# A change to a kernel

A Trainium2 kernel in raw Bass. Each change is traced through the code before it is run; then its result is given, and at the end why.

## The inputs

From the reference program:

~~~python
kernel_name = 'mk_adaln_ffn_d2_seqx_r8_23f270'
~~~

The reference program's inputs, by name, type and shape:

~~~text
x: float32 [2, 512, 128]
cond_1024: float32 [2, 128]
mask_Bx1x1xS_ff0: float32 [2, 1, 1, 512]
L0_cond_c_attn_w: float32 [128, 384]
L0_cond_c_attn_b: float32 [384]
L0_cond_c_proj_w: float32 [128, 128]
L0_cond_c_proj_b: float32 [128]
L0_cond_uk_w: float32 [128, 128]
L0_cond_uk_b: float32 [128]
L0_cond_uv_w: float32 [128, 128]
L0_cond_uv_b: float32 [128]
L0_ffn_expert_tokens: float32 [8, 128]
L0_ffn_W1: float32 [8, 128, 512]
L0_ffn_b1: float32 [8, 512]
L0_ffn_W2: float32 [8, 512, 512]
L0_ffn_b2: float32 [8, 512]
L0_ffn_W3: float32 [8, 512, 128]
L0_ffn_b3: float32 [8, 128]
L1_cond_weight: float32 [1, 128, 128, 1]
L1_ffn_gate_w: float32 [128, 8]
L1_ffn_c_fc: float32 [8, 128, 512]
L1_ffn_fc_bias: float32 [8, 1, 512]
L1_ffn_c_proj: float32 [8, 512, 128]
L1_ffn_proj_bias: float32 [8, 1, 128]
~~~

## The kernel

This version passes the check below. Parts that the changes do not touch are left out, as marked.

~~~python
from contextlib import ExitStack
import concourse.bass as bass
from concourse import mybir
ALU = mybir.AluOpType
ACT = mybir.ActivationFunctionType
F32 = mybir.dt.float32
BF16 = mybir.dt.bfloat16
F16 = mybir.dt.float16
I32 = mybir.dt.int32
U32 = mybir.dt.uint32
AX_X = mybir.AxisListType.X
P = 128
B, S, D = 2, 512, 128
R = S // P
H, HD = 16, 8
G = 4
NG = H // G
KC = S // P
E = 8
HID = 512
HC = HID // P
# ... lines 22 to 30 left out
IMG = 32
LEAD = 7
GATHERED = 3
SLOTS0 = B * S
NB = (2 * B * S + E * (P - 1) + LEAD) // P
CAP = int(1.25 * B * S * 2 / E)
CT = -(-CAP // P)
LAST = CAP - (CT - 1) * P
# ... lines 39 to 41 left out
IN_UP = 16.0
W_UP = 128.0
DOWN = 1.0 / (IN_UP * W_UP)
PRODUCTS = ((0, 0), (0, 1), (1, 0))
W_TILES = HC * HC + 2 * HC
PAIRS = E // 2
# ... lines 48 to 55 stand in the diff
    3 * E * HC + 5, 3 * E * HC + 5 + E)
N_ROWS = ROW_IMG + B
# ... lines 58 to 63 left out
UNITS = score_units()
# ... lines 65 to 68 left out
def build(nc, x, cond, mask, attn_w, attn_b, proj_w, proj_b, uk_w, uk_b, uv_w, uv_b,
          et, W1, b1, W2, b2, W3, b3, l1w, gate_w, c_fc, fc_b, c_proj, pr_b, out):
    ctx = ExitStack()
    with ctx:
        def dram(name, shape, dt):
            return nc.dram_tensor(name, shape, dt).ap()
        def sem(name):
            return ctx.enter_context(nc.semaphore(name))
        q_rows_d = [dram(f"q_rows{b}", (ROWS, H, S), BF16) for b in range(B)]
# ... lines 78 to 86 stand in the diff
            early = sb("early", [P, 4, H, 32], F32, pre)
            hsel, place, onec, vplace = (early[:, n] for n in range(4))
            k32 = sb("k32", [P, B, IMG + S], F32, pre)
            xT = sb("xT", [P, B, S], F32, pre)
            q32 = sb("q32", [P, B, S], F32, pre)
# ... lines 92 to 103 left out
        zeros = w2_sb[HC - 1][1][:, 2 * 2 * HID:]
        w1_all = [sb(f"w1_sb{q}", [P, E * HID], F16) for q in range(2)]
        w1_sb = [[w1_all[q][:, m * E * P:(m + 1) * E * P] for q in range(2)] for m in range(HC)]
        w_ring = [sb(f"w_ring{n}", [P, E * P]) for n in range(W_RING)]
        x_sb = sb("x_sb", [P, B, R, D])
        sent = sb("sent", [P, B, 2, R, D + 1])
        ident = sb("ident", [P, P])
# ... lines 111 to 118 left out
        iota_e = sb("iota_e", [P, R, E])
        base0 = sb("base0", [P, E])
# ... lines 121 to 131 stand in the diff
        oh = sb("oh", [P, 2, B, R, E])
        ohsum = sb("ohsum", [P, B, R, E])
        cnt = sb("cnt", [P, 2, B, E])
        cntb = sb("cntb", [P, 2, B, E], BF16)
        rank = sb("rank", [P, 2, B, R, E])
# ... lines 137 to 145 stand in the diff
        sel = sb("sel", [P, B, R, E])
        slot_no = sb("slot_no", [P, CAP], F16)
# ... lines 148 to 187 left out
        prb_sb = sb("prb_sb", [P, E, D])
        back = sb("back", [P, 2, B, R, D])
        early0 = back[:, :, :, :, :].rearrange("p k b r d -> p (k b r d)").bitcast(F16)
        onehot0 = early0[:, 0:GATHERED * B * R * P].rearrange("p (i q n) -> p i q n", i=GATHERED, q=B * R)
        xg_lead = early0[:, GATHERED * B * R * P:GATHERED * (B * R * P + 2 * D + 2)].rearrange(
# ... lines 193 to 199 stand in the diff
            xgT = sb("xgT", [P, 2, 2, P], F16, f0)
            h32 = sb("h32", [P, 2, HID], F32, f0)
            z32 = sb("z32", [P, HID], F32, f0)
# ... lines 203 to 220 stand in the diff
        (x_in, rows_in, wqkv_in, uk_in, cond_in, mask_in, misc_in, b3_in, w_hi, w_lo, l1w_in,
         zero_out, zero0_out) = sems(
            "x_in rows_in wqkv_in uk_in cond_in mask_in misc_in b3_in w_hi w_lo l1w_in "
            "zero_out zero0_out")
        w_in = [sem(f"w_in{n}") for n in range(W_RING)]
        pool_step, dve_step, act_step, ident_ready, consts, zeroed = sems(
            "pool_step dve_step act_step ident_ready consts zeroed")
        (xT_done, xT_ready, cols_done, cols_ready, img_done, qkv_done, qkv_ready, hi_ready,
         mid_ready, parts_ready, v_done, v_ready, simg_done, simg_ready, vimg_done, vimg_ready,
         var_ready, sqrt_ready, wc_ready, wcT_done, wcT_ready, mask_ready, kbd_ready, vplace_ready) = sems(
# ... lines 231 to 233 left out
        rows_out = [sem(f"rows_out{n}") for n in range(2 * B)]
        fill_ready, filled, trimmed, masked, wqk_ready, own_ready = sems(
            "fill_ready filled trimmed masked wqk_ready own_ready")
        a_done, a_used, m_parts, s_done, exp_done, cut_ready, pv_done, o_ready, cnt_ready, slot_ready, tab_ready = sems(
            "a_done a_used m_parts s_done exp_done cut_ready pv_done o_ready cnt_ready slot_ready tab_ready")
        qk_in = [sem(f"qk_in{n}") for n in range(SLOTS)]
        max_in = [sem(f"max_in{n}") for n in range(SLOTS)]
        sent0, tx_done, xgT_ready, mm1_done, gelu1_done, h1_ready, mm2_done, gelu2_done, h2_ready, \
            mm3_done, y_ready = sems(
                "sent0 tx_done xgT_ready mm1_done gelu1_done h1_ready mm2_done gelu2_done h2_ready "
                "mm3_done y_ready")
        hi1_ready, hi2_ready, z_copied, tz_done = sems("hi1_ready hi2_ready z_copied tz_done")
        xg_in = [sem(f"xg_in{n}") for n in range(2)]
# ... lines 247 to 263 stand in the diff
            def step(ins):
                nonlocal steps
                steps += 1
                ins.then_inc(stepped, 1)
                eng.wait_ge(stepped, steps)
# ... lines 269 to 292 left out
        def merged(one, two):
            at = sorted([(i / len(one), 0, p) for i, p in enumerate(one)]
# ... lines 295 to 298 left out
        for n in range(groups + LAG):
            first = a_pieces(n) if n < groups + 1 else []
            if n == groups:
                first = first + tail(0)
# ... lines 303 to 308 left out
        def bank(n):
            return pair[n // 2][:, n % 2, :] if n < 4 else single[n - 4][:, :]
        FC_BANKS = (2, 3, 6, 7)
        XC_BANKS = ((0, 1), (4, 5))
# ... lines 313 to 323 left out
        def table(eng, row, first, n):
            _, values = nc.values_load_multi_w_load_instructions(
# ... lines 326 to 346 left out
        def _(sp):
# ... lines 348 to 368 left out
            def store_parts(b):
                for i in range(2):
                    n = 2 * b + i
                    rows = (k_rows_d if i else q_rows_d)[b].rearrange("(c d) h t -> (d h) c t", d=HD)
                    width = IMG + S if i else S
# ... lines 374 to 423 left out
            def load_block(i, first):
                s = i % 2
                sp.wait_ge(xgT_ready, i - 1)
                sp.dma_start(xg[:, s], x0_d[bass.ds(first, P), :]
                             ).then_inc(xg_in[s], 16)
            def collect(src, signals):
                by_token = src[1:FREE1].rearrange("(k b p r) d -> k b p r d", k=2, b=B, r=R)
                for b in range(B):
                    for k in range(2):
                        sp.dma_start(back[:, k, b], by_token[k, b]).then_inc(signals[b], 16)
            sp.wait_ge(a_done, a_at[("on", B - 1, R - 1)] + 1)
            sp.dma_start(b3_sb[:, :], b3.rearrange("e d -> (e d)").partition_broadcast(P)).then_inc(b3_in, 16)
            sp.wait_ge(a_used, len(a_order))
            sp.wait_ge(sent0, 16 * B * R * 2)
            for i in range(GATHERED, GATHERED + 2):
                load_block(i, i * SLOTS0)
            for i in range(GATHERED):
                sp.dma_start(xg_lead[:, i, :], x0_d[i * SLOTS0:i * SLOTS0 + P, :]).then_inc(lead_in, 16)
            for i in range(GATHERED + 2, LEAD):
                load_block(i, i * SLOTS0)
            sp.wait_ge(tab_ready, 1)
            for i in range(LEAD, NB):
                load_block(i, *table(mybir.EngineType.SP, 1, i, 1))
# ... lines 447 to 467 stand in the diff
                sp.dma_start(out[b].rearrange("(p r) d -> p r d", r=R), x_sb[:, b]).then_inc(out_sent, 16)
            sp.wait_ge(out_sent, 16 * B)
        @block.gpsimd
        def _(pool):
# ... lines 472 to 477 left out
            pool.affine_select(out=ident[:, :], in_=ident[:, :], compare_op=ALU.not_equal, fill=1.0, base=0,
                               pattern=[[-1, P]], channel_multiplier=1).then_inc(ident_ready, 1)
            for t, v in ((identb, 0.0), (identh, 0.0), (causal_a, 0.0), (tri, 1.0),
                         (onesb, 1.0), (hmask, 1.0)):
                last = pool.memset(t[:, :], v)
            pool.memset(zero_row[:, :], 0.0)
            step(pool.memset(early[:, 0:3], 0.0))
            pool.affine_select(out=identb[:, :], in_=identb[:, :], compare_op=ALU.not_equal, fill=1.0,
                               base=0, pattern=[[-1, P]], channel_multiplier=1)
            pool.affine_select(out=identh[:, :], in_=identh[:, :], compare_op=ALU.not_equal, fill=1.0,
                               base=0, pattern=[[-1, P]], channel_multiplier=1)
            pool.affine_select(out=causal_a[:, :], in_=causal_a[:, :], compare_op=ALU.is_ge, fill=MASKED,
                               base=0, pattern=[[-1, P]], channel_multiplier=1)
            pool.affine_select(out=tri[:, :], in_=tri[:, :], compare_op=ALU.is_ge, fill=0.0, base=-1,
                               pattern=[[1, P]], channel_multiplier=-1)
            step(pool.affine_select(out=hmask[:, :], in_=hmask[:, :], compare_op=ALU.is_ge, fill=0.0,
                                    base=0, pattern=[[-HD, H]], channel_multiplier=1))
            step(pool.affine_select(out=hmask[:, :], in_=hmask[:, :], compare_op=ALU.is_ge, fill=0.0,
                                    base=HD - 1, pattern=[[HD, H]], channel_multiplier=-1))
# ... lines 497 to 502 left out
            any_f = {"allow_small_or_imprecise_dtypes": True}
            pool.iota(slot_no[:, :], [[1, CAP]], base=1, channel_multiplier=0, **any_f)
            pool.iota(iota_e[:, :, :], [[0, R], [1, E]], base=0, channel_multiplier=0, **any_f)
            pool.iota(base0[:, :], [[SLOTS0, E]], base=0, channel_multiplier=0, **any_f)
            step(pool.iota(tcut[:, :, :], [[0, E], [P, SLOTS0 // P]], base=0, channel_multiplier=0, **any_f))
            pool.memset(tcut[:, 0:LEAD, 0], float(2 * B * S))
# ... lines 509 to 518 stand in the diff
            step(pool.tensor_copy(mpart[:, 1, :], mres[:, :]))
            pool.tensor_tensor(mpart[:, 2, :], mres[:, :], mpart[:, 1, :], ALU.subtract).then_inc(mask_ready, 1)
# ... lines 521 to 533 left out
            def cut(n, k):
                v, w = s_index(n, k), p_index(n, k)
                kc, heads, _ = UNITS[k - 1]
                width = S - kc * P
                probs = p_ring[:, w % P_RING, 0:heads * width].rearrange("p (h t) -> p h t", h=heads)[:, :, 0:P]
                pool.wait_ge(exp_done, v + 1)
                pool.affine_select(out=probs, in_=probs, compare_op=ALU.is_ge, fill=0.0, base=0,
                                   pattern=[[0, heads], [1, P]], channel_multiplier=-1).then_inc(cut_ready, 1)
            for piece in schedule:
                if piece[0] != "s" or piece[2] == 0:
                    continue
                _, n, k = piece
                for tile in range(W_RING, W3_FIRST):
                    if load_at[tile - W_RING] == s_index(n, k):
                        load_weights(tile)
                        if tile < W_RING + N_CLEAR0:
                            pool.dma_start(x0_clear[tile - W_RING], zeros[:, 0:run].rearrange("p (o c) -> p o c", o=1)
                                           .broadcast_to([P, x0_clear.shape[2], run])).then_inc(zero0_out, 16)
                cut(n, k)
            def dispatch(b, k, slots, dst, signal):
                for r in range(R):
                    row = sent[:, b, k, r, :]
                    pool.indirect_dma_start(
                        dst, bass.IndirectOffsetOnAxis(ap=slots[:, k, b, r:r + 1], axis=0),
                        row.bitcast(F16) if dst is x0_d else row, None).then_inc(signal, 16)
            for n in range(W3_FIRST, LAST_PAIR):
                load_weights(n)
            pool.wait_ge(zero_out, 16 * N_CLEAR)
# ... lines 562 to 572 left out
            for i in range(NB):
                if i + LAST_PAIR + 2 < W_TILES:
                    load_weights(i + LAST_PAIR + 2)
                if LEAD <= i < LEAD + E // 2:
                    two = slice(2 * (i - LEAD), 2 * (i - LEAD) + 2)
# ... lines 578 to 583 stand in the diff
                                   ).then_inc(l1w_in, 16)
                if i:
# ... lines 586 to 588 left out
                pool.wait_ge(y_ready, i + 1)
                ids = id_now[:, i % 2:i % 2 + 1] if i >= GATHERED - 1 else xg_lead[:, i, 2 * D:].bitcast(I32)
# ... lines 591 to 613 stand in the diff
            act.dma_start(uk_sb, uk_w).then_inc(uk_in, 16)
            act.dma_start(uv_sb, uv_w).then_inc(uk_in, 16)
            act.wait_ge(fill_ready, 1)
            for t, col in ((qr, 1), (kr, 2)):
                flat = t[:, :, :, :].rearrange("p s j t -> p (s j t)").bitcast(F32)
                act.activation(flat, fill[:, 0:1].broadcast_to([P, flat.shape[1]]), ACT.Identity,
                               bias=fill[:, col:col + 1]).then_inc(filled, 1)
                if col == 1:
                    act.wait_ge(wqkv_in, 16)
                    act.copy(wqk[:, :, :].rearrange("p i (d h) -> p i d h", h=H),
                             wqkv[:, 0:2 * D].rearrange("p (i h d) -> p i d h", i=2, d=HD)).then_inc(wqk_ready, 1)
                    act.wait_ge(rows_in, 16 * 9)
# ... lines 626 to 639 stand in the diff
                src = k32[:, b, :] if i else q32[:, b, :]
                act.wait_ge(qkv_ready, n + 1)
                act.copy(part[:, n, 0, 0:w], src).then_inc(hi_ready, 1)
                act.wait_ge(mid_ready, n + 1)
                act.copy(part[:, n, 1, 0:w], res[:, i, 0:w]).then_inc(act_step, 1)
            act.wait_ge(var_ready, 1)
            act.activation(nrm[:, :, 2], nrm[:, :, 1], ACT.Sqrt).then_inc(sqrt_ready, 1)
            def high_part(n):
                act.wait_ge(w_in[n % W_RING], 16 * (n // W_RING + 1))
                act.activation(w_tile(n)[1][0], w_ring[n % W_RING][:, :], ACT.Copy, scale=W_UP).then_inc(w_hi, 1)
# ... lines 650 to 652 left out
            for piece in schedule:
                if piece[0] != "s":
                    continue
                _, n, k = piece
# ... lines 657 to 669 left out
                kc, heads, _ = UNITS[k - 1]
                width = heads * (S - kc * P)
# ... lines 672 to 710 left out
            for e in range(E):
                act.activation(fc16[0][:, e], fc_sb[:, e], ACT.Copy, scale=W_UP)
                act.activation(cp16[0][:, e], cp_sb[:, e].rearrange("p c d -> p (c d)"), ACT.Copy, scale=W_UP
                               ).then_inc(fc_hi, 1)
            for b in range(B):
# ... lines 716 to 734 stand in the diff
                        act.wait_ge(hT_ready, 2 * e - 1 + c // 2)
                    act.activation(h1_32[:, c, :], bank(FC_BANKS[c])[:, 0:CAP], ACT.Gelu,
                                   bias=cols[:, ROW_FC + e * HC + c:ROW_FC + e * HC + c + 1], scale=DOWN
                                   ).then_inc(hid_done, 1)
                    if c % 2:
                        act.wait_ge(hid_done, e * HC + c + 1)
                        if e >= 2:
                            act.wait_ge(z_done, e - 1)
                        act.activation(hT[:, e % 2, 0, c - 1:c + 1, :], h1_32[:, c - 1:c + 1, :], ACT.Copy,
                                       scale=IN_UP).then_inc(hT_hi, 1)
            act.wait_ge(p_ready, 1)
            for b in range(B):
                act.wait_ge(back1_in[b], 32)
                for r in range(R):
                    ins = act.activation(back[:, 1, b, r, :], back[:, 1, b, r, :], ACT.Copy,
                                         scale=p_sb[:, 1, b, r:r + 1])
                ins.then_inc(weighted, 1)
        @block.tensor
        def _(pe):
            mm, tr = pe.matmul, pe.transpose
# ... lines 755 to 810 left out
            def score(n, t, hp):
# ... lines 812 to 816 left out
                for i in range(2):
                    j = 2 * hp + i
                    to = a_bank(("score", n, t, hp))[:, i, :]
# ... lines 820 to 997 left out
            def logits(b):
                pe.wait_ge(xcT_ready, b + 1)
# ... lines 1000 to 1002 left out
                ins.then_inc(lg_done, 1)
            for b in range(B):
                for r in range(R):
                    pe.wait_ge(x1_ready, b * R + r + 1)
                    ins = mm(bank(XC_BANKS[b][1])[:, r * D:(r + 1) * D], x_sb[:, b, r, :], wcT_sb[:, b, :],
                             start=True, stop=True)
                ins.then_inc(xcT_done, 1)
                for r in range(R):
                    ins = mm(bank(XC_BANKS[b][0])[:, r * D:(r + 1) * D], wcT_sb[:, b, :], x_sb[:, b, r, :],
                             start=True, stop=True)
                ins.then_inc(xc_done, 1)
                logits(b)
            c1 = cntb[:, :, :, :].rearrange("p k b e -> p (k b) e")
# ... lines 1016 to 1027 stand in the diff
                    if e:
                        pe.wait_ge(bank_read, e)
                    for q in range(B * R):
                        pe.wait_ge(onehot_ready, e * B * R + q + 1)
                        b, r = divmod(q, R)
# ... lines 1033 to 1044 stand in the diff
                pe.wait_ge(tgT_ready, e + 1)
                for c in range(HC):
                    n = e * HC + c
                    if e:
                        pe.wait_ge(hid_done, n - HC + 1)
                    for i, (wq, xq) in enumerate(PRODUCTS):
                        ins = mm(bank(FC_BANKS[c])[:, 0:CAP], fc16[wq][:, e, c * P:(c + 1) * P],
                                 tgT[:, e % 2, xq, :], start=(i == 0), stop=(i == len(PRODUCTS) - 1))
                    ins.then_inc(fc_done, 1)
            def project(e):
# ... lines 1055 to 1082 stand in the diff
            tt, ts, copy = dve.tensor_tensor, dve.tensor_scalar, dve.tensor_copy
            dve.memset(zeros[:, :], 0.0).then_inc(zeroed, 1)
# ... lines 1085 to 1094 left out
            copy(uvT, bank(2)[:, 2 * P:3 * P]).then_inc(cols_ready, 1)
# ... lines 1096 to 1407 left out
            def split_weights(e):
                dve.wait_ge(fc_hi, e + 1)
                for raw, (hi, lo) in ((fc_sb[:, e], fc16), (cp_sb[:, e].rearrange("p c d -> p (c d)"), cp16)):
                    ins = dve.scalar_tensor_tensor(out=lo[:, e], in0=raw, scalar=W_UP, in1=hi[:, e],
                                                   op0=ALU.mult, op1=ALU.subtract)
                ins.then_inc(fc_lo, 1)
# ... lines 1414 to 1416 left out
            for b in range(B):
                dve.wait_ge(back_in[b], 32)
                step(tt(back[:, 0, b], back[:, 0, b], back[:, 1, b], ALU.add))
                for r in range(R):
# ... lines 1421 to 1429 stand in the diff
                choose(b)
# ... lines 1431 to 1468 stand in the diff
                for q in range(B * R):
                    b, r = divmod(q, R)
                    ts(onehot[e % 2][:, q, :], slot_no[:, :], sel[:, b, r, e:e + 1], None, ALU.is_equal
                       ).then_inc(onehot_ready, 1)
            def copy_low(e):
                dve.wait_ge(early_done, 2 * e + 2)
                dve.wait_ge(tgT_hi, e + 1)
# ... lines 1476 to 1490 stand in the diff
                                         ).then_inc(tgT_ready, 1)
            def split_h(e):
                for half in range(2):
                    mine = slice(2 * half, 2 * half + 2)
                    dve.wait_ge(hT_hi, 2 * e + half + 1)
                    dve.scalar_tensor_tensor(out=hT[:, e % 2, 1, mine, :], in0=h1_32[:, mine, :], scalar=IN_UP,
                                             in1=hT[:, e % 2, 0, mine, :], op0=ALU.mult, op1=ALU.subtract
# ... lines 1498 to 1513 stand in the diff
            for b in range(B):
                dve.wait_ge(xc_hi, b + 1)
                dve.scalar_tensor_tensor(out=xc16[1][:, b].rearrange("p (r d) -> p r d", d=D),
# ... lines 1517 to 1551 stand in the diff
                for r in range(R):
                    ins = dve.scalar_tensor_tensor(out=x_sb[:, b, r, :], in0=back[:, 0, b, r, :],
                                                   scalar=p_sb[:, 0, b, r:r + 1], in1=x_sb[:, b, r, :],
                                                   op0=ALU.mult, op1=ALU.add)
                step(ins)
                dve.wait_ge(weighted, b + 1)
                tt(x_sb[:, b], x_sb[:, b], back[:, 1, b], ALU.add).then_inc(r_ready, 1)
# ... lines 1559 to 1575 left out
    for i, (shape, dtype) in enumerate(_OUTS):
# ... lines 1577 to 1581 left out
~~~

## The check

Each version is built for the chip and then run in the instruction-level simulator with its race detector on. The run must end, and the outputs must be finite and agree with the reference within bounds. A version can fail by a data race, a semaphore race, a deadlock, NaN or inf, wrong values, a read of memory that it has not written, or a refusal by the build. The simulator fills memory that was never written with NaN and refuses most reads of bytes that still belong to an earlier tile. The race detector takes semaphore waits and drains, with what follows from them, as order. Queue order serves between TensorE's matmuls and transposes, except in the row-tile case below; on another engine it does not order a compute instruction's write after an earlier compute instruction's read, whatever the distance. It also counts as data races, when nothing orders them, two engines on one PSUM bank and 32-partition quadrant, reads included; two matmuls from different row tiles of one tiling mode into one bank and quadrant; and two Pool instructions in which different Q7 cores both read or both write the same 16 partitions, the cores being counted from each operand's start partition. A wait on an engine's compute instruction covers its earlier compute instructions. Most reads of SBUF or PSUM bytes last written under another tensor's name are refused, padding included.

## Change 1, to the kernel above

~~~diff
--- before.py
+++ after.py
@@ -48,8 +48,11 @@
 W3_FIRST = HC + (PAIRS - 1) * HC
 LAST_PAIR = W3_FIRST + HC
 W_RING = 4
-DUMP1 = E * CAP
-EARLY = 3
+CHUNKS = E * CAP // P
+PER_PAIR = CHUNKS // PAIRS
+assert CHUNKS * P == E * CAP and PER_PAIR * PAIRS == CHUNKS and E * CAP % (2 * P) == 0
+DROPPED = 4 * CHUNKS * P
+EARLY = 4
 PREPARED = 5
 ROW_B1, ROW_B2, ROW_FC, ROW_QK, ROW_UK, ROW_PROJ, ROW_UV, ROW_ET, ROW_IMG = (
     0, E * HC, 2 * E * HC, 3 * E * HC, 3 * E * HC + 2, 3 * E * HC + 3, 3 * E * HC + 4,
@@ -78,9 +81,9 @@
         k_rows_d = [dram(f"k_rows{b}", (ROWS, H, IMG + S), BF16) for b in range(B)]
         FREE1 = 1 + 2 * B * S
         x0_d = dram("x0_slots", (E * SLOTS0, 2 * D + 2), F16)
-        x1_d = dram("x1_slots", (DUMP1 + 2 * B * S, D + 1), F32)
+        xc_d = dram("xc_rows", (1 + B * S, D), F32)
         y0_d = dram("y0_rows", (FREE1, D), F32)
-        y1_d = dram("y1_rows", (FREE1 + E * CT * P, D), F32)
+        y1_d = dram("y1_rows", (FREE1 + CHUNKS * P, D), F32)
         def sb(name, shape, dt=F32, stack=ctx):
             return stack.enter_context(nc.sbuf_tensor(name, shape, dt))
         with ExitStack() as pre:
@@ -121,11 +124,7 @@
         tcut = sb("tcut", [1, E, SLOTS0 // P])
         bidx = sb("bidx", [1, NB, E])
         warm = sb("warm", [P, 2])
-        dump = sb("dump", [P, 2 * B * R])
-        rank_d = sb("rank_d", [P, 2, B, R])
         lg = sb("lg", [P, B, R, E])
-        free_row = sb("free_row", [P, E, CT])
-        is_free = sb("is_free", [P, CT])
         top_v = sb("top_v", [P, B, R, 8])
         top_i = sb("top_i", [P, B, R, 8], U32)
         top_f = sb("top_f", [P, B, R, 8])
@@ -137,9 +136,7 @@
         pick = sb("pick", [P, 2, B, R, E])
         slot_f = sb("slot_f", [P, 2, B, R])
         rank_f = sb("rank_f", [P, 2, B, R])
-        keep = sb("keep", [P, 2, B, R])
         slot0 = sb("slot0", [P, 2, B, R], I32)
-        slot1 = sb("slot1", [P, 2, B, R], I32)
         p_sb = sb("p_sb", [P, 2, B, R])
         dl = sb("dl", [P, B, R])
         th = sb("th", [P, B, R])
@@ -193,7 +190,17 @@
             "p (i n) -> p i n", i=GATHERED)
         id_all = sb("id_all", [P, NB], I32)
         id_now = sb("id_now", [P, 2], I32)
-        id1 = sb("id1", [P, E, CT], I32)
+        token_id = sb("token_id", [P, 2, B, R])
+        chunk_no = sb("chunk_no", [P, CHUNKS])
+        free_row = sb("free_row", [P, CHUNKS])
+        is_free = sb("is_free", [P, CHUNKS])
+        is_second = sb("is_second", [P, CHUNKS])
+        id1 = sb("id1", [P, CHUNKS], I32)
+        row1 = sb("row1", [P, CHUNKS], I32)
+        lost = sb("lost", [P, 2, B, R])
+        slot1 = sb("slot1", [P, 2, B, R], I32)
+        at_chunk = sb("at_chunk", [P, 2, 2 * B * R], I32)
+        at_chunk_f = sb("at_chunk_f", [P, 2, 2 * B * R])
         xcT = sb("xcT", [P, B, R, P])
         with ExitStack() as f0:
             xg = sb("xg", [P, 2, 2 * D + 2], F16, f0)
@@ -203,18 +210,25 @@
             h1 = sb("h1", [P, 2, 2, HID], F16, f0)
             h2 = sb("h2", [P, 2, 2, HID], F16, f0)
             y_sb = sb("y_sb", [P, 2, D], F32, f0)
-        tg = sb("tg", [P, 2, CT, D + 1])
+        tg = sb("tg", [P, (E - EARLY) // 2, PER_PAIR, D])
         tgT = sb("tgT", [P, 2, 2, CAP], F16)
         hT = sb("hT", [P, 2, 2, HC, CAP], F16)
-        z_sb = [sb(f"z_sb{n}", [P, CT, D]) for n in range(2)]
-        z_sb += [w1_sb[n][1].bitcast(F32)[:, 0:CT * D].rearrange("p (c d) -> p c d", c=CT) for n in range(2)]
+        z_sb = [w1_all[n // 3][:, :].bitcast(F32)[:, n % 3 * PER_PAIR * D:(n % 3 + 1) * PER_PAIR * D]
+                .rearrange("p (c d) -> p c d", c=PER_PAIR) for n in range(PAIRS)]
+        within16 = w_ring[0][:, :].bitcast(F16)[:, 0:2 * B * R * P].rearrange("p (n w) -> p n w", w=P)
+        chunk16 = w_ring[1][:, :].bitcast(F16)[:, 0:2 * B * R * CHUNKS].rearrange("p (n c) -> p n c", c=CHUNKS)
+        def own_chunks(e):
+            first = 0 if e % 2 == 0 else CAP // P
+            last = CT - 1 if e % 2 == 0 else 0
+            return [(first + t, 0, P, t * P) if e % 2 == 0 else (first + t, 0, P, t * P - (P - LAST))
+                    for t in range(CT) if t != last] + [
+                    (first + last, 0 if e % 2 == 0 else P - LAST, LAST if e % 2 == 0 else P,
+                     last * P)]
         fc16, cp16 = ([t[:, :].rearrange("p (e n) -> p e n", e=E) for t in w2_sb[k]] for k in range(2))
         onehot = [t[:, 0:B * R * CAP].rearrange("p (q n) -> p q n", q=B * R)
                   for t in (w2_sb[2][1], w2_sb[3][1])]
         xc16 = [w2_sb[3][0][:, q * B * R * D:(q + 1) * B * R * D].rearrange("p (b n) -> p b n", b=B)
                 for q in range(2)]
-        tg_early = [w1_sb[e][0].bitcast(F32)[:, 0:CT * (D + 1)].rearrange("p (c d) -> p c d", c=CT)
-                    for e in range(EARLY)]
         h1_32 = w2_sb[2][0][:, :].bitcast(F32)[:, 0:HC * CAP].rearrange("p (c n) -> p c n", c=HC)
         def sems(names):
             return [sem(n) for n in names.split()]
@@ -247,17 +261,17 @@
         lead_in, marked, id_copied = sems("lead_in marked id_copied")
         y_out = [sem(f"y_out{n}") for n in range(2)]
         back_in = [sem(f"back_in{n}") for n in range(B)]
-        x1_ready, xc_done, xc_ready, xcT_done, xcT_ready, lg_done, cnt1_ready, rank1_done, slot1_ready, dl_ready, \
-            th_ready, sent1 = sems(
-                "x1_ready xc_done xc_ready xcT_done xcT_ready lg_done cnt1_ready rank1_done slot1_ready dl_ready "
-                "th_ready sent1")
+        x1_ready, xc_done, xc_ready, xcT_done, xcT_ready, lg_done, cnt1_ready, rank1_done, dl_ready, th_ready, \
+            xc_out, split_slots, id_done, id1_ready, row1_ready = sems(
+                "x1_ready xc_done xc_ready xcT_done xcT_ready lg_done cnt1_ready rank1_done dl_ready th_ready "
+                "xc_out split_slots id_done id1_ready row1_ready")
         fc_hi, fc_lo, hid_done, hT_hi = sems("fc_hi fc_lo hid_done hT_hi")
-        xc_hi, xc_lo, onehot_ready, early_done, tgT_hi, early_in, id_ready, p_ready, weighted = sems(
-            "xc_hi xc_lo onehot_ready early_done tgT_hi early_in id_ready p_ready weighted")
+        xc_hi, xc_lo, onehot_ready, early_done, tgT_hi, p_ready, weighted = sems(
+            "xc_hi xc_lo onehot_ready early_done tgT_hi p_ready weighted")
         tt_done, tgT_ready, fc_done, hT_ready, z_done, z_ready, r_ready, out_sent = sems(
             "tt_done tgT_ready fc_done hT_ready z_done z_ready r_ready out_sent")
-        tg_in = [sem(f"tg_in{n}") for n in range(2)]
-        z_out = [sem(f"z_out{n}") for n in range(4)]
+        tg_in = [sem(f"tg_in{n}") for n in range(E - EARLY)]
+        z_out = sem("z_out")
         back1_in = [sem(f"back1_in{n}") for n in range(B)]
         def stepper(eng, stepped):
             steps = 0
@@ -447,21 +461,11 @@
             for s in range(2):
                 sp.wait_ge(y_out[s], 16 * ((NB - s + 1) // 2))
             collect(y0_d, back_in)
-            def load_expert(e, to, signal):
-                if e >= EARLY + 2:
-                    sp.wait_ge(tgT_ready, e - 1)
-                whole = e * CAP + (CT - 1) * P
-                sp.dma_start(to[:, 0:CT - 1], x1_d[e * CAP:whole, :]
-                             .rearrange("(c p) d -> p c d", p=P)).then_inc(signal, 16)
-                sp.dma_start(to[0:LAST, CT - 1], x1_d[whole:whole + LAST, :]).then_inc(signal, 16)
-            sp.wait_ge(sent1, 16 * B * R * 2)
-            for e in (EARLY, EARLY + 1, *range(EARLY), *range(EARLY + 2, E)):
-                if e < EARLY:
-                    load_expert(e, tg_early[e], early_in)
-                else:
-                    load_expert(e, tg[:, e % 2], tg_in[e % 2])
-            for s in range(4):
-                sp.wait_ge(z_out[s], 16 * CT * (E // 4))
+            for b in range(B):
+                sp.wait_ge(xc_ready, b + 1)
+                sp.dma_start(xc_d[1 + b * S:1 + (b + 1) * S].rearrange("(p r) d -> p r d", r=R),
+                             sent[:, b, 0, :, 0:D]).then_inc(xc_out, 16)
+            sp.wait_ge(z_out, 16 * CHUNKS)
             collect(y1_d, back1_in)
             for b in range(B):
                 sp.wait_ge(r_ready, b + 1)
@@ -509,10 +513,9 @@
             pool.iota(bidx[:, :, :], [[1, NB], [0, E]], base=-LEAD, channel_multiplier=0, **any_f)
             for b in range(B):
                 for k in range(2):
-                    pool.iota(sent[:, b, k].bitcast(I32)[:, :, D], [[1, R]], base=1 + (k * B + b) * S,
-                              channel_multiplier=R)
-            pool.iota(free_row[:, :, :], [[CT * P, E], [P, CT]], base=FREE1, channel_multiplier=1, **any_f)
-            pool.iota(dump[:, :], [[P, 2 * B * R]], base=DUMP1, channel_multiplier=1, **any_f).then_inc(consts, 1)
+                    last = pool.iota(sent[:, b, k].bitcast(I32)[:, :, D], [[1, R]], base=1 + (k * B + b) * S,
+                                     channel_multiplier=R)
+            last.then_inc(consts, 1)
             pool.wait_ge(mask_in, 16)
             step(pool.tensor_copy(mpart[:, 0, :], mask_sb[:, :]))
             step(pool.tensor_tensor(mres[:, :], mask_sb[:, :], mpart[:, 0, :], ALU.subtract))
@@ -578,6 +581,12 @@
                     pool.dma_start(fc_sb[:, two, :], c_fc[two].rearrange("e p n -> p e n")).then_inc(l1w_in, 16)
                     pool.dma_start(cp_sb[:, two], c_proj[two].rearrange("e (c p) n -> p e c n", p=P)
                                    ).then_inc(l1w_in, 16)
+                if i == LEAD + E // 2 + 1:
+                    pool.iota(token_id[:, :, :, :], [[B * S, 2], [S, B], [1, R]], base=1, channel_multiplier=R,
+                              **any_f)
+                    pool.iota(chunk_no[:, :], [[1, CHUNKS]], base=0, channel_multiplier=0, **any_f)
+                    pool.iota(free_row[:, :], [[P, CHUNKS]], base=FREE1, channel_multiplier=1, **any_f
+                              ).then_inc(consts, 1)
                 if i == LEAD + E // 2:
                     pool.dma_start(prb_sb[:, :, :].rearrange("p e d -> p (e d)"),
                                    pr_b.rearrange("e o d -> (e o d)").partition_broadcast(P)
@@ -591,23 +600,33 @@
                 pool.indirect_dma_start(
                     y0_d, bass.IndirectOffsetOnAxis(ap=ids, axis=0),
                     y_sb[:, i % 2, :], None).then_inc(y_out[i % 2], 16)
-            for n in range(2 * B):
-                k, b = divmod(n, B)
-                if n < 2:
-                    pool.wait_ge(xc_ready, 2 * (n + 1))
-                    pool.wait_ge(slot1_ready, n + 1)
-                else:
-                    pool.wait_ge(sent1, 16 * R * n)
-                dispatch(b, k, slot1, x1_d, sent1)
-            for e in range(E):
+            def gather_rows(e):
+                pool.wait_ge(xc_out, 16 * B)
+                pool.wait_ge(row1_ready, 1)
+                first = 0 if e % 2 == 0 else CT
+                for c in range(first, CT if e % 2 == 0 else PER_PAIR):
+                    j = e // 2 * PER_PAIR + c
+                    pool.indirect_dma_start(
+                        tg[:, (e - EARLY) // 2, c, :], None, xc_d,
+                        bass.IndirectOffsetOnAxis(ap=row1[:, j:j + 1], axis=0)).then_inc(tg_in[e - EARLY], 16)
+            def scatter_rows(e):
+                pool.wait_ge(id1_ready, 1)
                 pool.wait_ge(z_ready, e + 1)
-                if e < EARLY:
-                    pool.wait_ge(id_ready, e + 1)
-                for c in range(CT):
-                    k = P if c < CT - 1 else LAST
+                first = 0 if e % 2 == 0 else CT - 1
+                for c in range(first, CT - 1 if e % 2 == 0 else PER_PAIR):
+                    j = e // 2 * PER_PAIR + c
                     pool.indirect_dma_start(
-                        y1_d, bass.IndirectOffsetOnAxis(ap=id1[0:k, e, c:c + 1], axis=0),
-                        z_sb[e % 4][0:k, c, :], None).then_inc(z_out[e % 4], 16)
+                        y1_d, bass.IndirectOffsetOnAxis(ap=id1[:, j:j + 1], axis=0),
+                        z_sb[e // 2][:, c, :], None).then_inc(z_out, 16)
+            gather_rows(EARLY)
+            pool.wait_ge(tg_in[0], 16 * CT)
+            gather_rows(EARLY + 1)
+            scatter_rows(0)
+            for e in range(EARLY + 2, E):
+                gather_rows(e)
+                scatter_rows(e - EARLY - 1)
+            for e in range(E - EARLY - 1, E):
+                scatter_rows(e)
         @block.scalar
         def _(act):
             act.dma_start(wqkv[:, :], attn_w).then_inc(wqkv_in, 16)
@@ -626,14 +645,13 @@
                     own = slice(ROW_QK, ROW_UK + 1)
                     act.copy(rows_own[own, :].rearrange("p (d h) -> p d h", h=H), by_dim(rows_sb[own, :])
                              ).then_inc(own_ready, 1)
-            x1_clear = x1_d[0:DUMP1].rearrange("(p n w) d -> p n (w d)", p=P, n=4)
             y1_clear = y1_d[1:FREE1].rearrange("(p n w) d -> p n (w d)", p=P, n=2)
             act.wait_ge(zeroed, 1)
             act.wait_ge(x_in, 16)
-            for target in (x1_clear, y1_clear):
-                _, runs, width = target.shape
-                act.dma_start(target, zeros[:, 0:2 * width].bitcast(F32).rearrange("p (o c) -> p o c", o=1)
-                              .broadcast_to([P, runs, width])).then_inc(zero_out, 16)
+            _, runs, width = y1_clear.shape
+            act.dma_start(y1_clear, zeros[:, 0:2 * width].bitcast(F32).rearrange("p (o c) -> p o c", o=1)
+                          .broadcast_to([P, runs, width])).then_inc(zero_out, 16)
+            act.dma_start(xc_d[0:1], zeros[0:1, 0:2 * D].bitcast(F32)).then_inc(zero_out, 16)
             for n in range(2 * B):
                 b, i = divmod(n, 2)
                 w = IMG + S if i else S
@@ -716,19 +734,20 @@
                 act.wait_ge(xcT_done, b + 1)
                 act.copy(xcT[:, b].rearrange("p r n -> p (r n)"), bank(XC_BANKS[b][1])).then_inc(xcT_ready, 1)
                 act.wait_ge(xc_done, b + 1)
-                for k in range(2):
-                    act.copy(sent[:, b, k, :, 0:D],
-                             bank(XC_BANKS[b][0]).rearrange("p (r d) -> p r d", d=D)
-                             ).then_inc(xc_ready, 1)
+                act.copy(sent[:, b, 0, :, 0:D], bank(XC_BANKS[b][0]).rearrange("p (r d) -> p r d", d=D)
+                         ).then_inc(xc_ready, 1)
                 act.activation(xc16[0][:, b], bank(XC_BANKS[b][0]), ACT.Copy, scale=IN_UP).then_inc(xc_hi, 1)
-            for e in range(EARLY):
+            act.wait_ge(dl_ready, 1)
+            act.activation(th[:, :, :], dl[:, :, :], ACT.Tanh, scale=0.5).then_inc(th_ready, 1)
+            def copy_high(e):
                 act.wait_ge(early_done, 2 * e + 1)
                 if e >= 2:
                     act.wait_ge(fc_done, (e - 1) * HC)
                 act.copy(tgT[:, e % 2, 0, :], bank(0)[:, 0:CAP]).then_inc(tgT_hi, 1)
-            act.wait_ge(dl_ready, 1)
-            act.activation(th[:, :, :], dl[:, :, :], ACT.Tanh, scale=0.5).then_inc(th_ready, 1)
+            copy_high(0)
             for e in range(E):
+                if e + 1 < EARLY:
+                    copy_high(e + 1)
                 for c in range(HC):
                     act.wait_ge(fc_done, e * HC + c + 1)
                     if e and c % 2 == 0:
@@ -1016,12 +1035,11 @@
             for n in range(2 * B):
                 if n < 2:
                     pe.wait_ge(cnt1_ready, n + 1)
-                to = bank(6 if n == 0 else 7)[:, n * E:(n + 1) * E]
+                to = bank(7)[:, n * E:(n + 1) * E]
                 ins = mm(to, tri[:, :], c1[:, n, :], start=True, stop=(n == 0))
                 for before in range(n):
                     ins = mm(to, onesb[:, :], c1[:, before, :], start=False, stop=(before == n - 1))
-                if n in (0, 2 * B - 1):
-                    ins.then_inc(rank1_done, 1)
+            ins.then_inc(rank1_done, 1)
             def gather(e):
                 for part, (parts_made, bank_read) in enumerate(((xc_hi, tgT_hi), (xc_lo, tgT_ready))):
                     pe.wait_ge(parts_made, B)
@@ -1033,12 +1051,21 @@
                         ins = mm(bank(part)[:, 0:CAP], xc16[part][:, b, r * D:(r + 1) * D], onehot[e % 2][:, q, :],
                                  start=(q == 0), stop=(q == B * R - 1))
                     ins.then_inc(early_done, 1)
+            def chunk_ids():
+                pe.wait_ge(split_slots, 2)
+                for n in range(2 * B * R):
+                    ins = mm(bank(5)[:, 0:CHUNKS], within16[:, n, :], chunk16[:, n, :], start=(n == 0),
+                             stop=(n == 2 * B * R - 1))
+                ins.then_inc(id_done, 1)
             def transpose_t(e):
-                pe.wait_ge(tg_in[e % 2], 32 * ((e - EARLY) // 2 + 1))
-                pe.wait_ge(tgT_ready, max(e - 1, EARLY))
-                for c in range(CT):
-                    k = P if c < CT - 1 else LAST
-                    ins = tr(bank(e % 2)[:, c * P:c * P + k], tg[0:k, e % 2, c, 0:D], ident[0:k, 0:k])
+                pe.wait_ge(tg_in[e - EARLY], 16 * (CT if e % 2 == 0 else PER_PAIR - CT))
+                if e % 2:
+                    pe.wait_ge(tg_in[e - 1 - EARLY], 16 * CT)
+                pe.wait_ge(tgT_hi, EARLY)
+                pe.wait_ge(tgT_ready, max(e - 1, EARLY if e > EARLY else 0))
+                for c, at, end, to in own_chunks(e):
+                    ins = tr(bank(e % 2)[:, to:to + end - at], tg[at:end, (e - EARLY) // 2, c, :],
+                             ident[at:end, at:end])
                 ins.then_inc(tt_done, 1)
             def hidden(e):
                 pe.wait_ge(fc_lo, e + 1)
@@ -1055,28 +1082,29 @@
                 pe.wait_ge(hT_ready, (e + 1) * 2)
                 if e >= 2:
                     pe.wait_ge(z_ready, e - 1)
-                for t in range(CT):
-                    k = P if t < CT - 1 else LAST
+                for t, (_, at, end, to) in enumerate(own_chunks(e)):
                     for c in range(HC):
                         for i, (wq, hq) in enumerate(PRODUCTS):
-                            ins = mm(bank(4 + e % 2)[0:k, t * P:t * P + D],
-                                     hT[:, e % 2, hq, c, t * P:t * P + k], cp16[wq][:, e, c * D:(c + 1) * D],
-                                     start=(c == 0 and i == 0), stop=(c == HC - 1 and i == len(PRODUCTS) - 1))
+                            ins = mm(bank(4 + e % 2)[at:end, t * D:(t + 1) * D],
+                                     hT[:, e % 2, hq, c, to:to + end - at], cp16[wq][:, e, c * D:(c + 1) * D],
+                                     start=(c == 0 and i == 0), stop=(c == HC - 1 and i == len(PRODUCTS) - 1),
+                                     tile_position=(0, at))
                 ins.then_inc(z_done, 1)
-            gather(0)
-            for e in range(EARLY):
-                if e + 1 < EARLY:
-                    gather(e + 1)
+            def prepare(e):
+                if e < EARLY:
+                    gather(e)
+                else:
+                    transpose_t(e)
+            prepare(0)
+            for e in range(E):
+                if e + 1 < E:
+                    prepare(e + 1)
                 hidden(e)
-                if e:
+                if e == 0:
+                    chunk_ids()
+                else:
                     project(e - 1)
-            transpose_t(EARLY)
-            for e in range(EARLY - 1, E):
-                if e + 2 < E:
-                    transpose_t(e + 2)
-                if e + 1 < E:
-                    hidden(e + 1)
-                project(e)
+            project(E - 1)
         @block.vector
         def _(dve):
             step = stepper(dve, dve_step)
@@ -1421,9 +1449,6 @@
                     dve.scalar_tensor_tensor(out=x_sb[:, b, r, :], in0=back[:, 0, b, r, :], scalar=0.5,
                                              in1=x_sb[:, b, r, :], op0=ALU.mult, op1=ALU.add
                                              ).then_inc(x1_ready, 1)
-            dve.memset(tg[:, :, CT - 1, :], 0.0)
-            for e in range(EARLY):
-                dve.memset(tg_early[e][:, CT - 1, :], 0.0)
             def choices(b):
                 dve.wait_ge(lg_done, b + 1)
                 step(copy(lg[:, b].rearrange("p r e -> p (r e)"), bank(2 + b)[:, 0:R * E]))
@@ -1431,38 +1456,53 @@
                 step(dve.tensor_reduce(cnt[:, :, b, :], oh[:, :, b].rearrange("p k r e -> p k e r"), AX_X,
                                        ALU.add))
                 copy(cntb[:, :, b, :], cnt[:, :, b, :]).then_inc(cnt1_ready, 1)
-            def slots(first, last, got):
-                n = last - first
+            def ranks():
                 sets = "p k b r e -> p (k b) r e"
-                rank_s = rank[:, :, :, :, :].rearrange(sets)[:, first:last]
-                oh_s = oh[:, :, :, :, :].rearrange(sets)[:, first:last]
-                step(copy(rank_s[:, :, 0, :], got.rearrange("p (q e) -> p q e", e=E)))
+                rank_s = rank[:, :, :, :, :].rearrange(sets)
+                oh_s = oh[:, :, :, :, :].rearrange(sets)
+                dve.wait_ge(rank1_done, 1)
+                step(copy(rank_s[:, :, 0, :], bank(7)[:, 0:2 * B * E].rearrange("p (q e) -> p q e", e=E)))
                 for r in range(1, R):
                     step(tt(rank_s[:, :, r, :], rank_s[:, :, r - 1, :], oh_s[:, :, r - 1, :], ALU.add))
-                flat4 = lambda t: t.rearrange("p q r e -> p (q r) e")
-                flat3 = lambda t: t[:, :, :, :].rearrange("p k b r -> p (k b r)")[:, first * R:last * R]
-                pick_f = flat4(pick[:, :, :, :, :].rearrange(sets)[:, first:last])
-                step(tt(pick_f, flat4(oh_s), flat4(rank_s), ALU.mult))
-                step(dve.tensor_reduce(flat3(rank_f), pick_f, AX_X, ALU.add))
-                mine = dump[:, first * R:last * R]
-                ts(flat3(keep), flat3(rank_f), float(CAP), None, ALU.is_lt)
-                step(tt(flat3(rank_d), flat3(rank_f), mine, ALU.subtract))
-                for q in range(first, last):
-                    ins = dve.scalar_tensor_tensor(out=slot_f[:, q // B, q % B, :], in0=top_f[:, q % B, :, q // B],
-                                                   scalar=float(CAP), in1=rank_d[:, q // B, q % B, :],
-                                                   op0=ALU.mult, op1=ALU.add)
-                step(ins)
-                step(tt(flat3(slot_f), flat3(slot_f), flat3(keep), ALU.mult))
-                tt(flat3(slot1), flat3(slot_f), mine, ALU.add).then_inc(slot1_ready, 1)
+                step(tt(pick[:, :, :, :, :].rearrange("p k b r e -> p (k b r) e"),
+                        oh[:, :, :, :, :].rearrange("p k b r e -> p (k b r) e"),
+                        rank[:, :, :, :, :].rearrange("p k b r e -> p (k b r) e"), ALU.mult))
             choices(0)
-            dve.wait_ge(rank1_done, 1)
-            slots(0, 1, bank(6)[:, 0:E])
             choices(1)
-            dve.wait_ge(rank1_done, 2)
-            slots(1, 2 * B, bank(7)[:, E:2 * B * E])
+            ranks()
             tt(ohsum[:, :, :, :], oh[:, 0], oh[:, 1], ALU.add)
             step(tt(sel[:, :, :, :], pick[:, 0], pick[:, 1], ALU.add))
             step(tt(sel[:, :, :, :], sel[:, :, :, :], ohsum[:, :, :, :], ALU.add))
+            def split_slot_numbers():
+                flat = lambda t: t[:, :, :, :].rearrange("p k b r -> p (k b r)")
+                step(dve.tensor_reduce(flat(rank_f), pick[:, :, :, :, :].rearrange("p k b r e -> p (k b r) e"),
+                                       AX_X, ALU.add))
+                ts(flat(lost), flat(rank_f), float(CAP), float(DROPPED), ALU.is_ge, ALU.mult)
+                for k in range(2):
+                    ins = dve.scalar_tensor_tensor(out=slot_f[:, k], in0=top_f[:, :, :, k], scalar=float(CAP),
+                                                   in1=rank_f[:, k], op0=ALU.mult, op1=ALU.add)
+                step(ins)
+                step(tt(flat(slot1), flat(slot_f), flat(lost), ALU.add))
+                ts(at_chunk[:, 0, :], flat(slot1), P - 1, None, ALU.bitwise_and)
+                step(ts(at_chunk[:, 1, :], flat(slot1), P.bit_length() - 1, None, ALU.arith_shift_right))
+                copy(at_chunk_f[:, 1, :], at_chunk[:, 1, :])
+                step(ts(at_chunk_f[:, 0, :], at_chunk[:, 0, :], 1.0, None, ALU.add))
+                for n in range(2 * B * R):
+                    ins = ts(within16[:, n, :], slot_no[:, 0:P], at_chunk_f[:, 0, n:n + 1], None, ALU.is_equal)
+                ins.then_inc(split_slots, 1)
+                wide = [P, 2 * B * R, CHUNKS]
+                step(tt(chunk16, chunk_no[:, :].rearrange("p (o c) -> p o c", o=1).broadcast_to(wide),
+                        at_chunk_f[:, 1, :].rearrange("p (n o) -> p n o", o=1).broadcast_to(wide), ALU.is_equal))
+                tt(chunk16, chunk16, flat(token_id).rearrange("p (n o) -> p n o", o=1).broadcast_to(wide),
+                   ALU.mult).then_inc(split_slots, 1)
+            def row_numbers():
+                dve.wait_ge(id_done, 1)
+                ids = bank(5)[:, 0:CHUNKS]
+                ts(is_second[:, :], ids, float(B * S), float(-B * S), ALU.is_gt, ALU.mult)
+                step(ts(is_free[:, :], ids, 0.0, None, ALU.is_equal))
+                tt(row1[:, :], is_second[:, :], ids, ALU.add).then_inc(row1_ready, 1)
+                step(tt(is_free[:, :], is_free[:, :], free_row[:, :], ALU.mult))
+                tt(id1[:, :], is_free[:, :], ids, ALU.add).then_inc(id1_ready, 1)
             def mark(e):
                 if e >= 2:
                     dve.wait_ge(early_done, 2 * (e - 1))
@@ -1476,15 +1516,10 @@
                 if e >= 2:
                     dve.wait_ge(fc_done, (e - 1) * HC)
                 copy(tgT[:, e % 2, 1, :], bank(1)[:, 0:CAP]).then_inc(tgT_ready, 1)
-            def result_rows(e, ids):
-                step(ts(is_free[:, :], ids, 0.0, None, ALU.is_equal))
-                step(tt(is_free[:, :], is_free[:, :], free_row[:, e, :], ALU.mult))
-                return tt(id1[:, e, :], is_free[:, :], ids, ALU.add)
             def copy_t(e):
                 dve.wait_ge(tt_done, e - EARLY + 1)
                 if e >= 2:
                     dve.wait_ge(fc_done, (e - 1) * HC)
-                result_rows(e, tg[:, e % 2].bitcast(I32)[:, :, D])
                 step(ts(tgT[:, e % 2, 0, :], bank(e % 2)[:, 0:CAP], IN_UP, None, ALU.mult))
                 dve.scalar_tensor_tensor(out=tgT[:, e % 2, 1, :], in0=bank(e % 2)[:, 0:CAP], scalar=IN_UP,
                                          in1=tgT[:, e % 2, 0, :], op0=ALU.mult, op1=ALU.subtract
@@ -1498,16 +1533,16 @@
                                              ).then_inc(hT_ready, 1)
             def add_bias(e):
                 dve.wait_ge(z_done, e + 1)
-                if e >= 4:
-                    dve.wait_ge(z_out[e % 4], 16 * CT * (e // 4))
                 got = bank(4 + e % 2)
-                dve.scalar_tensor_tensor(out=z_sb[e % 4][:, 0:CT - 1, :],
+                whole = own_chunks(e)[0][0]
+                c, at, end, _ = own_chunks(e)[-1]
+                dve.scalar_tensor_tensor(out=z_sb[e // 2][:, whole:whole + CT - 1, :],
                                          in0=got[:, 0:(CT - 1) * D].rearrange("p (c d) -> p c d", d=D),
                                          scalar=DOWN, in1=prb_sb[:, e:e + 1, :].broadcast_to([P, CT - 1, D]),
                                          op0=ALU.mult, op1=ALU.add)
-                dve.scalar_tensor_tensor(out=z_sb[e % 4][0:LAST, CT - 1, :],
-                                         in0=got[0:LAST, (CT - 1) * D:CT * D], scalar=DOWN,
-                                         in1=prb_sb[0:LAST, e, :], op0=ALU.mult, op1=ALU.add
+                dve.scalar_tensor_tensor(out=z_sb[e // 2][at:end, c, :],
+                                         in0=got[at:end, (CT - 1) * D:CT * D], scalar=DOWN,
+                                         in1=prb_sb[at:end, e, :], op0=ALU.mult, op1=ALU.add
                                          ).then_inc(z_ready, 1)
             tt(dl[:, :, :], top_v[:, :, :, 0], top_v[:, :, :, 1], ALU.subtract).then_inc(dl_ready, 1)
             mark(0)
@@ -1517,35 +1552,29 @@
                                          in0=sent[:, b, 0, :, 0:D], scalar=IN_UP,
                                          in1=xc16[0][:, b].rearrange("p (r d) -> p r d", d=D),
                                          op0=ALU.mult, op1=ALU.subtract).then_inc(xc_lo, 1)
-            for e in range(EARLY):
+            for e in range(E):
                 if e + 1 < EARLY:
                     mark(e + 1)
-                copy_low(e)
+                if e < EARLY:
+                    copy_low(e)
+                else:
+                    copy_t(e)
+                if e == 0:
+                    dve.wait_ge(consts, 2)
+                    split_slot_numbers()
+                    row_numbers()
+                    dve.wait_ge(th_ready, 1)
+                    ts(p_sb[:, 0], th[:, :, :], 0.5, 0.5, ALU.mult, ALU.add)
+                    ts(p_sb[:, 1], th[:, :, :], -0.5, 0.5, ALU.mult, ALU.add).then_inc(p_ready, 1)
                 if PREPARED + e < E:
                     split_weights(PREPARED + e)
                 if e:
                     split_h(e - 1)
-                    if e >= 2:
-                        add_bias(e - 2)
-            dve.wait_ge(th_ready, 1)
-            ts(p_sb[:, 0], th[:, :, :], 0.5, 0.5, ALU.mult, ALU.add)
-            ts(p_sb[:, 1], th[:, :, :], -0.5, 0.5, ALU.mult, ALU.add).then_inc(p_ready, 1)
-            for e in range(PREPARED + EARLY, E):
-                split_weights(e)
-            add_bias(EARLY - 2)
-            split_h(EARLY - 1)
-            copy_t(EARLY)
-            for e in range(EARLY - 1, E):
-                if e + 2 < E:
-                    copy_t(e + 2)
-                if e == EARLY - 1:
-                    dve.wait_ge(early_in, 32 * EARLY)
-                    for n in range(EARLY):
-                        result_rows(n, tg_early[n].bitcast(I32)[:, :, D]).then_inc(id_ready, 1)
-                        dve.wait_ge(id_ready, n + 1)
-                if e + 1 < E:
-                    split_h(e + 1)
-                add_bias(e)
+                if e >= 2:
+                    add_bias(e - 2)
+            split_h(E - 1)
+            add_bias(E - 2)
+            add_bias(E - 1)
             dve.wait_ge(p_ready, 1)
             for b in range(B):
                 dve.wait_ge(back1_in[b], 32)
~~~

### Trace

1. The diff in order.
 - Constants: `CHUNKS`, `PER_PAIR`, `DROPPED`; `EARLY` goes 3→4.
 - DRAM: `x1_d` becomes `xc_d` (1025 rows), and `y1_d` shrinks.
 - SBUF: small tensors are removed or moved; `tg` is reshaped; `z_sb` lies on `w1_all`; `within16` and `chunk16` lie on `w_ring[0]` and `w_ring[1]`; `own_chunks` is new.
 - Semaphores: `tg_in` has four, `z_out` has one, five are new.
 - SP stores `xc` rows. Pool gets late iotas, `gather_rows` and `scatter_rows`.
 - Act clears `xc_d[0:1]`, copies `sent` once, and interleaves `copy_high`.
 - PE puts ranks in bank 7 and ids in bank 5, with new transpose and project slices and a new order.
 - DVE gets `ranks`, `split_slot_numbers`, `row_numbers`, new `add_bias` slices and a new order.

2. Shapes. CAP=320, CT=3, LAST=64, CHUNKS=20, PER_PAIR=5; the assert holds (2560=20·128=4·5·128). `own_chunks(0)` gives (0,0,128,0), (1,0,128,128), (2,0,64,256). `own_chunks(1)` gives (3,0,128,64), (4,0,128,192), (2,64,128,0). Slot 320 of a pair is chunk 2, partition 64, rank 0 of the odd expert, so the map agrees.

3. SBUF space. `tg` grows 3096→5120 bytes, two `z_sb` tensors (3072) go, about 460 bytes of small tensors go and 928 come. The net is below zero. Semaphores: eight leave, eight come.

4. Slot arithmetic. `slot_f` = 320·expert + rank. Lost choices gain 10240, so their chunk number is at least 80 and matches none of 0..19. Low bits plus 1 are compared with `slot_no[:, 0:P]`=1..128. `token_id` = 1+1024k+512b+4p+r, at most 2048. Is F16 in `chunk16` too coarse? Integers up to 2048 are exact in F16, and each output is a sum with at most one nonzero term. Exact.

5. Row numbers. Ids above 1024 lose 1024, giving 1+token; id 0 gives row 0, the zero row. `xc_d[1+b*S:...]` with `(p r)` has the same order. `id1` is the id or 2049+128c+p, at most 4608, inside 4609 rows and unique within each scatter, as the Trainium skill on DMA requires. Dropped rows stay at the zeros of `y1_clear`.

6. The integer operations. `slot1` is I32, written from exact floats, then masked by 127 and shifted by 7. The Trainium skill on scalar operands says raw-bit logic is exact. Whether the builder encodes an integer immediate as raw bits is not printed; the literals are Python integers, and no line contradicts them.

7. Overlays. `within16` takes 16·128 F16 = 4096 bytes, all of a ring tile; `chunk16` takes 640 bytes. Could a weight reader still be active? DVE reaches this after the first expert phase has delivered `back`, and the `step` waits close DVE's own earlier reads. `z_sb[2]` ends at float 1920 of 2048; `z_sb[3]` uses `w1_all[1]`. The first phase's W1 readers are finished by then. Names stay `w_ring` and `w1_all`, and all elements read are written first.

8. `tg` lies over the `f0` tensors. Gathers follow `xc_out` 32, which SP issues only after all `y_out`, so old readers are done. The even expert gathers chunks 0..2 in full and the odd one 3,4; `transpose_t(5)` waits `tg_in[1]`≥32 and `tg_in[0]`≥48, which covers shared chunk 2. No stale byte is read.

9. Moved constants. `token_id`, `chunk_no` and `free_row` are made at i=12 of NB=23, and `consts` reaches 2. DVE waits `consts` 2 before reading. The first increment follows the last `sent` iota, which covers `tcut` and `bidx` on Pool. Closed.

10. Zero row. Act issues two clears on `zero_out`, as many as before, so `16 * N_CLEAR` retains its meaning. Pool waits for it before dispatch, hence before any gather. The source is `zeros`, written before `zeroed`.

11. Rank bank. All four groups go to bank 7, n·8 columns. Group 1's start clears bits of group 0, which is already complete, and data stays. DVE reads only after the one `rank1_done`. `hidden(0)` writes bank 7 after `gather(0)` has waited for `onehot_ready`, which DVE raises after `ranks`. No collision.

12. Bank 5. `chunk_ids` follows both `split_slots` increments; Act's earlier read of bank 5 ended before `logits(1)`. DVE reads ids three times. Could `project(1)` overwrite or collide? It waits `hT_ready` 4, raised by `split_h(1)` in DVE trip 2, after `row_numbers` in trip 0. Ordered.

13. Banks 0 and 1. `transpose_t(4)` uses bank 0, last read by `copy_high(3)`: `tgT_hi` 4 covers it. `transpose_t(5)` uses bank 1, last read by `copy_low(3)`: max(4,4)=4 covers it. `transpose_t(6)` waits 5 and `transpose_t(7)` waits 6, which cover `copy_t(4)` and `copy_t(5)`.

14. Row tiles. The 64-row transposes at partition 0 (e=4,6) write bank 0; those at partition 64 (e=5,7) write bank 1. Two row tiles of that mode never share a bank. In `project`, output partition 64 goes with `tile_position=(0, 64)`, which matches the Trainium skill's rule that the output start is the column tile. Each group finishes before the next start in its bank.

15. Waits, first trips. PE does gather 0, gather 1 (`tgT_hi` 1, `tgT_ready` 1), hidden 0, ids. DVE does mark 0, mark 1, `copy_low(0)`, split, then waits `id_done`. From DVE, gather 1 needs mark 1 and `copy_low(0)`, both earlier; from Act it needs `copy_high(0)`. Act does `copy_high(0)`, `copy_high(1)`, then gelu. No cycle.

16. Middle trip e=3. PE `transpose_t(4)` needs `tgT_ready` 3 and `tgT_hi` 4; Act gives the fourth at the start of its e=2, after `early_done` 7 and `fc_done` 8. Gather 3 part 1 needs `tgT_ready` 3 from `copy_low(2)`. Pool: gather 4, gather 5, scatter 0 (`z_ready` 1, DVE trip 2), gather 6, scatter 1 (DVE trip 3), gather 7, scatter 2 (DVE trip 4). Gather 6 is first needed at PE trip 5, gather 7 at trip 6, after those. No cycle.

17. Last trips. DVE ends with `split_h(7)`, `add_bias(6)`, `add_bias(7)`; PE ends with `project(7)`. Scatters count 5 per pair, 20 in all, so SP's 320 is reached. Chunk 2 is scattered only by the odd expert, after both halves are in `z_sb`. Act's `hT` rewrite still waits `z_done` e−1.

18. The riskiest new access is the bank 5 reuse, closed by `pe.wait_ge(hT_ready, (e + 1) * 2)`. What remains is builder acceptance of the integer immediates and of the unannotated transpose at partition 64. A pass is forecast.

Verdict before the run: it passes the check (chance of passing: 77 in 100).

### Result

The version passed the check. It also gave the right result on a Trainium2 chip.

## Why change 1 passed

A near version failed with a data race:

~~~text
RaceCondition: Single-core race (core 0)
READ(at_chunk_f) without proper synchronization with prior op WRITE(at_chunk_f) which is DVE instruction #605, but this READ is only synchronized with DVE instructions through #604.
Prior Instruction I-8114 : DVE TensorCopy wait:S[dve_step]>=120 out=[dt.float32@at_chunk_f_set+16:[[32, 128], [1, 16]]] in=[dt.int32@at_chunk_set+16:[[32, 128], [1, 16]]] 
Current Instruction I-8131 : DVE TensorTensor out=[dt.float16@w_ring1_set:[[2048, 128], [1, 320]]] in=[dt.float32@chunk_no_set:[[20, 128], [0, 16], [1, 20]], dt.float32@at_chunk_f_set+16:[[32, 128], [1, 16], [0, 20]]] op=AluOpType.is_equal  update:S[dve_step]++1
~~~

From that version to this one:

~~~diff
--- before.py
+++ after.py
@@ -1062,5 +1062,6 @@
                 if e % 2:
                     pe.wait_ge(tg_in[e - 1 - EARLY], 16 * CT)
-                pe.wait_ge(tgT_ready, e - 1)
+                pe.wait_ge(tgT_hi, EARLY)
+                pe.wait_ge(tgT_ready, max(e - 1, EARLY if e > EARLY else 0))
                 for c, at, end, to in own_chunks(e):
                     ins = tr(bank(e % 2)[:, to:to + end - at], tg[at:end, (e - EARLY) // 2, c, :],
@@ -1485,6 +1486,6 @@
                 ts(at_chunk[:, 0, :], flat(slot1), P - 1, None, ALU.bitwise_and)
                 step(ts(at_chunk[:, 1, :], flat(slot1), P.bit_length() - 1, None, ALU.arith_shift_right))
+                copy(at_chunk_f[:, 1, :], at_chunk[:, 1, :])
                 step(ts(at_chunk_f[:, 0, :], at_chunk[:, 0, :], 1.0, None, ALU.add))
-                copy(at_chunk_f[:, 1, :], at_chunk[:, 1, :])
                 for n in range(2 * B * R):
                     ins = ts(within16[:, n, :], slot_no[:, 0:P], at_chunk_f[:, 0, n:n + 1], None, ALU.is_equal)
~~~

Sixteen DVE instructions fill `within16`. The `is_equal` that fills `chunk16` then reads `at_chunk_f[:, 1, :]`, and no `step` stands between it and those sixteen. The value comes from `copy(at_chunk_f[:, 1, :], at_chunk[:, 1, :])`. This version issues that copy before `step(ts(at_chunk_f[:, 0, :], at_chunk[:, 0, :], 1.0, None, ALU.add))`. `step` increments `dve_step` on the add and makes DVE wait for it. By the check's stated rule, a wait on an engine's compute instruction covers its earlier compute instructions, so this wait covers the copy too.

The near version issued the copy after that step. Its message names the pair: the copy, I-8114, is DVE instruction #605, and the reader, I-8131, is ordered only through #604. The copy itself carries `S[dve_step]>=120`, likely the wait of the preceding add, so that wait could not cover it. The same write and read exist in both versions; only the side of the `step` differs. The other hunk, the waits in `transpose_t`, does not touch this pair. It adds the `tgT_hi` wait on which step 13 rests for bank 0, and the message says nothing of it.

The Vector engine page says the DRAIN does not make a same-engine read-after-write safe, but also that one intervening DVE op removed the stale read. With sixteen between, harm from the near version's order on a chip is not shown; no chip run of that order is given.

The trace in hindsight. The forecast was right, but no step tests the order of the `at_chunk_f` copy and its reader. Steps 4 and 6 settle only the arithmetic of the slot split, so the place where the near version broke went unexamined.

Step 12 is false in "DVE reads ids three times": `is_second`, `is_free`, `row1` and `id1` each read it, which makes four. Its ordering holds, since all four precede `split_h(1)`.

Step 7 rests on left-out lines for the earlier readers of `w_ring` and W1, and step 10 for the value of `N_CLEAR`. The pass settles step 18's doubts: the build accepts the integer immediates and the transpose at partition 64, and the values come out right on the chip too.

To carry over. In a chain of small DVE operations with explicit `step` waits, list for each read which write it needs and check that this write is issued at or before the stepped instruction whose wait precedes the read.
